# A change to a kernel

A Trainium2 kernel in Tile. Each change is traced through the code before it is run; then its result is given, and at the end why.

## The inputs

The reference program's inputs, by name, type and shape:

~~~text
x: float32 [4096, 64]
adj: float32 [4096, 4096]
L0_gnn_weight: float32 [64, 64]
L0_gnn_bias: float32 [64]
L1_gnn_W: float32 [64, 64]
L1_gnn_b: float32 [64]
L1_gnn_scale: float32 []
L1_gnn_Wq: float32 [64, 64]
L1_gnn_bq: float32 [64]
L1_gnn_scale_q: float32 []
L1_gnn_Wk: float32 [64, 64]
L1_gnn_bk: float32 [64]
L1_gnn_scale_k: float32 []
L1_gnn_att_bias: float32 []
L1_gnn_att_scale: float32 []
L2_gnn_W1: float32 [64, 64]
L2_gnn_wih1: float32 [192, 64]
L2_gnn_whh1: float32 [192, 64]
L2_gnn_bih1: float32 [192]
L2_gnn_bhh1: float32 [192]
L2_gnn_W2: float32 [64, 64]
L2_gnn_wih2: float32 [192, 64]
L2_gnn_whh2: float32 [192, 64]
L2_gnn_bih2: float32 [192]
L2_gnn_bhh2: float32 [192]
L3_gnn_W: float32 [64, 64]
~~~

## The kernel

This version passes the check below. Parts that the changes do not touch are left out, as marked.

~~~python
import math
from contextlib import ExitStack
import concourse.bass as bass
import concourse.tile as tile
from concourse import mybir
from concourse.masks import make_identity
from concourse._compat import with_exitstack
F32 = mybir.dt.float32
BF16 = mybir.dt.bfloat16
I32 = mybir.dt.int32
AF = mybir.ActivationFunctionType
ALU = mybir.AluOpType
AX = mybir.AxisListType
I16 = mybir.dt.int16
F8 = mybir.dt.float8e4
P = 128
D = 64
NH = 2
CW = 512
# ... lines 20 to 22 left out
LN_EPS = 1e-5
# ... lines 24 to 30 left out
def general_kernel(ctx: ExitStack, tc: tile.TileContext, t: dict, out: bass.AP):
    nc = tc.nc
    adjT = t["adjT"]
    N = adjT.shape[0]
    NB = N // P
    HB = NB // NH
    HN = N // NH
    NCH = HN // CW
    const = ctx.enter_context(tc.tile_pool(name="const", bufs=1))
# ... lines 40 to 44 left out
    small = ctx.enter_context(tc.tile_pool(name="small", bufs=16))
    accp = ctx.enter_context(tc.tile_pool(name="acc", bufs=1, space=bass.MemoryType.PSUM))
# ... lines 47 to 62 left out
    X = []
# ... lines 64 to 71 left out
    b0 = load("b0", [D, 1], t["L0_b"])
# ... lines 73 to 80 left out
    w3 = load("w3", [D, D], t["L3_w"])
# ... lines 82 to 96 left out
    after = const.tile([P, P], F32, name="after")
    nc.vector.tensor_scalar(after, diff, 0.0, None, op0=ALU.is_gt)
    tri = const.tile([P, P], BF16, name="tri")
# ... lines 100 to 106 left out
    def stat(name="st"):
        return small.tile([P, HB], F32, tag="st", name=name)
    def rows(s, w=D):
        return bcast(s[:, :, None], [P, HB, w])
    def sumsq(v, w=D):
        sq = nm_tile("sq")
        nc.vector.tensor_tensor(sq[:, :, :w], v, v, ALU.mult)
        s = stat("ss")
        nc.vector.tensor_reduce(s, sq[:, :, :w], AX.X, ALU.add)
        return s
    def recip(v):
        r = stat("rc")
        nc.vector.reciprocal(r, v)
        return r
# ... lines 121 to 124 left out
    def relu_ln(xh, dst):
# ... lines 126 to 128 left out
        xc = nm_tile("xc")
# ... lines 130 to 133 left out
        nc.vector.scalar_tensor_tensor(dst, xc, 0.0, rows(recip(v)), op0=ALU.max, op1=ALU.mult)
# ... lines 135 to 148 left out
    def fm_tile(name="fm", **kw):
        return feat.tile([D + 1, HN], F32, tag=kw.pop("tag", "fm"), name=name, **kw)
    def linear(fm, w, k):
        ps = wkp.tile([P, HB, D], F32, tag="wk", name="ps_l")
# ... lines 153 to 164 left out
    def aggregate(m, lhs, weigh, descending, evac, post):
        pairs = list(range(NB // 2))[::-1] if descending else list(range(NB // 2))
        packed = m == D
        for h in range(NH):
            n_acc = NCH // 2 if packed else NCH
            banks = [accp.tile([P, CW], F32, tag=f"acc{c}", name=f"acc{c}") for c in range(n_acc)]
            if packed:
                accs = [banks[c // 2][(c % 2) * D:(c % 2) * D + D, :] for c in range(NCH)]
            else:
                accs = [bank[:m, :] for bank in banks]
# ... lines 175 to 181 left out
            behind = None
            for i, pair in enumerate(pairs):
# ... lines 184 to 186 left out
                for s in range(NCH // 2):
# ... lines 188 to 190 left out
                    behind = (i, pair, s, rhs)
# ... lines 192 to 199 left out
    def evac_copy(m):
        def evac(h, accs):
            agg[h] = feat.tile([D + 2, HN], F32, tag="agg", name="agg", bufs=2)
            if m == D:
                nc.vector.memset(agg[h][D:D + 1, :], 1.0)
            for c in range(NCH):
                cols = slice(c * CW, (c + 1) * CW)
                if c % 2:
                    nc.vector.tensor_copy(agg[h][:m, cols], accs[c])
                else:
                    nc.scalar.activation(agg[h][:m, cols], accs[c], AF.Copy)
        return evac
    S = {}
    def s_tile(layer, h, w=D):
# ... lines 214 to 218 left out
    def pre0(h):
        hn = nm_tile("h0")
        relu_ln(X[h], hn)
        fm = fm_tile("h0T")
# ... lines 223 to 225 left out
    def weigh0(h, i, pair, s, a):
# ... lines 227 to 229 left out
        cols = slice(s * 1024, (s + 1) * 1024)
        for j in (1, 0):
            first = i == 0 and j == 1
# ... lines 233 to 255 left out
    def post0(h):
        def add(g, n, ps):
            nc.vector.tensor_tensor(X[h][:, g:g + n, :], X[h][:, g:g + n, :], ps, ALU.add)
        to_nm(agg[h], D, D, add)
        pre1(h)
    qT, kT = {}, {}
    def lorentz(fm, w, es, dst, negate_time):
        hs = nm_tile("hs")
        nc.scalar.activation(hs, linear(fm, w, D + 1), AF.Copy)
        tm = stat("tm")
        nc.scalar.activation(tm, hs[:, :, 0], AF.Sigmoid)
        nc.vector.tensor_scalar(tm, tm, es, 1.1, op0=ALU.mult, op1=ALU.add)
        sq = sumsq(hs[:, :, 1:], D - 1)
        nc.vector.tensor_scalar(sq, sq, 1e-8, None, op0=ALU.max)
        r = recip(sq)
        t2 = stat("t2")
        nc.vector.tensor_tensor(t2, tm, tm, ALU.mult)
        nc.vector.scalar_tensor_tensor(t2, t2, -1.0, r, op0=ALU.add, op1=ALU.mult)
        nc.scalar.activation(t2, t2, AF.Sqrt)
        nc.vector.tensor_tensor(dst[:, :, 1:], hs[:, :, 1:], rows(t2, D - 1), ALU.mult)
        nc.vector.tensor_scalar(dst[:, :, 0], tm, -1.0 if negate_time else 1.0, None, op0=ALU.mult)
    def pre1(h):
        hn = nm_tile("h1")
        relu_ln(X[h], hn)
        fm = fm_tile("h1T")
# ... lines 281 to 292 left out
        for g in range(HB // 8):
# ... lines 294 to 296 left out
            cols = slice(g * 1024, (g + 1) * 1024)
            nc.scalar.activation(qT[h][:D, cols], ps[:D, :], AF.Copy)
            nc.vector.tensor_copy(qT[h][D:, cols], ps[:D, :])
    def weigh1(h, i, pair, s, a):
        kb = kT[pair // (HB // 2)][:, (pair % (HB // 2)) * P:(pair % (HB // 2) + 1) * P]
        ws = {}
        for c in (2 * s, 2 * s + 1):
            cols = slice(c * CW, (c + 1) * CW)
# ... lines 305 to 314 left out
    def post1(h):
        sup = nm_tile("sup")
        def take(g, n, ps):
            nc.scalar.activation(sup[:, g:g + n, :], ps, AF.Copy)
        to_nm(agg[h], D, D, take)
        sq = nm_tile("sq1")
        nc.vector.tensor_tensor(sq, sup, sup, ALU.mult)
        s = stat("space")
        nc.vector.tensor_reduce(s, sq[:, :, 1:], AX.X, ALU.add)
        nc.vector.tensor_tensor(s, s, sq[:, :, 0], ALU.subtract)
        abs_at_least(s, 1e-8)
        nc.scalar.activation(s, s, AF.Sqrt)
        nc.vector.tensor_tensor(sup, sup, rows(recip(s)), ALU.mult)
        nc.vector.tensor_tensor(X[h], X[h], sup, ALU.add)
        pre2(h)
    G, GT = {}, {}
    def source2(h, step, g, gT):
        G[step, h], GT[step, h] = g, gT
        to_fm(g, gT)
        nc.vector.tensor_copy(s_tile(2 + step, h), linear(gT, ggc_w[step][0], D))
# ... lines 335 to 338 left out
    def gates(h, step, dst):
        _, wih, whh = ggc_w[step]
        mT, xT, x = agg[h], GT[step, h], G[step, h]
# ... lines 342 to 356 left out
            d = feat.tile([P, 4, D], F32, tag="upd", name="upd", bufs=2)
# ... lines 358 to 361 left out
    def post2a(h):
        g = nm_tile("g1", tag="g1", bufs=2)
        gates(h, 0, g)
        source2(h, 1, g, fm_tile("g1T", tag="kT", bufs=2))
    def post2b(h):
        o = nm_tile("o2")
        gates(h, 1, o)
        nc.vector.tensor_tensor(X[h], X[h], o, ALU.add)
        pre3(h)
    def norm(v):
        s = sumsq(v)
        nc.vector.tensor_scalar(s, s, NORM_EPS2, None, op0=ALU.max)
        nc.scalar.activation(s, s, AF.Sqrt)
        return s
    def artanh(x):
        xc = stat("xc")
        nc.vector.tensor_scalar(xc, x, ARTANH_BOUND, None, op0=ALU.min)
        r = stat("at")
        nc.vector.tensor_scalar(r, xc, -1.0, 1.0, op0=ALU.mult, op1=ALU.add)
        q = recip(r)
        nc.vector.scalar_tensor_tensor(q, xc, 1.0, q, op0=ALU.add, op1=ALU.mult)
        nc.scalar.activation(q, q, AF.Ln)
        nc.vector.tensor_scalar(q, q, 0.5, None, op0=ALU.mult)
        x2 = stat("x2")
        nc.vector.tensor_tensor(x2, xc, xc, ALU.mult)
        p = stat("po")
# ... lines 388 to 390 left out
        nc.vector.scalar_tensor_tensor(p, p, 1.0, xc, op0=ALU.add, op1=ALU.mult)
        low = small.tile([P, HB], I32, tag="low", name="low", bufs=2)
        nc.vector.tensor_scalar(low, xc, 0.25, None, op0=ALU.is_lt)
        nc.vector.copy_predicated(q, low, p)
# ... lines 395 to 399 left out
    def rescale(v, length, n):
        nc.vector.tensor_tensor(length, length, recip(n), ALU.mult)
        nc.vector.tensor_tensor(v, v, rows(length), ALU.mult)
    def pre3(h):
        hn = nm_tile("h3")
        relu_ln(X[h], hn)
        fm = fm_tile("h3T")
        to_fm(hn, fm)
        mx = nm_tile("mx")
        nc.scalar.activation(mx, linear(fm, w3, D), AF.Copy)
        xn = norm(hn)
        mn = norm(mx)
        a = artanh(xn)
        nc.vector.tensor_tensor(a, a, mn, ALU.mult)
        nc.vector.tensor_tensor(a, a, recip(xn), ALU.mult)
        rescale(mx, tanh(a), mn)
        g = sumsq(mx)
        nc.vector.tensor_scalar(g, g, -1.0, 1.0, op0=ALU.mult, op1=ALU.add)
        nc.vector.tensor_scalar(g, g, 1e-15, None, op0=ALU.max)
        g = recip(g)
        nc.vector.tensor_scalar(g, g, 2.0, None, op0=ALU.mult)
        s = s_tile(4, h, D + 2)
        nc.vector.tensor_tensor(s[:, :, :D], mx, rows(g), ALU.mult)
        nc.vector.tensor_scalar(s[:, :, D], g, -1.0, None, op0=ALU.add)
        nc.vector.memset(s[:, :, D + 1], 1.0)
    out_nm = out.rearrange("(b p) d -> p b d", p=P)
    def post3(h):
        v = nm_tile("num")
        den, alpha = stat("den"), stat("alpha")
# ... lines 429 to 433 left out
        sgn = stat("sgn")
# ... lines 435 to 437 left out
        nc.vector.tensor_tensor(v, v, rows(recip(den)), ALU.mult)
        n = norm(v)
# ... lines 440 to 442 left out
        n = norm(v)
# ... lines 444 to 446 left out
        n = norm(v)
        rescale(v, artanh(n), n)
        nc.vector.tensor_scalar(v, v, 0.0, None, op0=ALU.max)
        n = norm(v)
        u = stat("u")
        nc.vector.tensor_copy(u, n)
        rescale(v, tanh(u), n)
        nc.vector.tensor_tensor(X[h], X[h], v, ALU.add)
        nc.sync.dma_start(out_nm[:, h * HB:(h + 1) * HB, :], X[h])
    for h in range(NH):
        pre0(h)
    aggregate(D, lhs_of(0), weigh0, True, evac0, post0)
    aggregate(D, lhs_of(1), weigh1, False, evac_copy(D), post1)
    aggregate(D, lhs_of(2), plain, False, evac_copy(D), post2a)
    aggregate(D, lhs_of(3), plain, False, evac_copy(D), post2b)
    aggregate(D + 2, lhs_of(4), plain, False, evac_copy(D + 2), post3)
NQ = 4
QB = 8
CB = 4
W0 = float(2.0 ** 27)
class Layout:
    def __init__(self):
        self.n = 0
        self.at = {}
        for name, width in (("w0", 2 * D), ("w1", 2 * D), ("wkq", 4 * D), ("gw1", 2 * D), ("gw2", 2 * D),
                            ("w3", 2 * D), ("b1", D), ("bkq", 2 * D), ("b0", 1), ("gb1", 6), ("gb2", 6),
                            ("scales", 5), ("g1", 8 * D), ("g2", 8 * D)):
            self.at[name] = slice(self.n, self.n + width)
            self.n += width
# ... lines 476 to 490 stand in the diff
@with_exitstack
def fast_kernel(ctx: ExitStack, tc: tile.TileContext, t: dict, out: bass.AP, flag: bass.AP):
    nc = tc.nc
    adjT = t["adjT"]
    N = adjT.shape[0]
    NB = N // P
    L = Layout()
    const = ctx.enter_context(tc.tile_pool(name="fconst", bufs=1))
# ... lines 499 to 505 stand in the diff
        return psp.tile([P, CW], F32, tag="one", name=name, bufs=4)
    def two(name):
        return psp.tile([P, 2 * CW], F32, tag="two", name=name, bufs=2)
    def bank(kind, name):
# ... lines 510 to 517 stand in the diff
    W = const.tile([P, L.at["scales"].stop], F32, name="W")
    x_nm = t["x"].rearrange("(b p) d -> p b d", p=P)
    xq = {}
    def load_x(q):
        xq[q] = b2(f"x{q}")
        nc.scalar.dma_start(xq[q], x_nm[:, q * QB:(q + 1) * QB, :])
    load_x(NQ - 1)
    S_.dma_start(W, t["consts"][:, :L.at["scales"].stop])
    for q in range(NQ - 1)[::-1]:
        load_x(q)
    def w(name, a=0, b=None):
        s = L.at[name]
        return W[:, s.start + a:s.stop if b is None else s.start + b]
# ... lines 531 to 533 left out
    G_.iota(diff, pattern=[[-1, P]], base=0, channel_multiplier=1, allow_small_or_imprecise_dtypes=True)
    after = b2("after", (P, P))
    V.tensor_scalar(after, diff, 0.0, None, op0=ALU.is_gt)
    tri = const.tile([P, P], BF16, name="ftri")
    V.scalar_tensor_tensor(tri, ident, -MAX_NEIGH, after, op0=ALU.mult, op1=ALU.add)
    upd = const.tile([P, P], BF16, name="fupd")
    V.tensor_scalar(upd, tri, -1.0, 1.0, op0=ALU.mult, op1=ALU.add)
    both = const.tile([P, D], F32, name="both")
    V.tensor_tensor(both, ident[:, :D], ident[:, D:], ALU.add)
    es = const.tile([P, 3], F32, name="es")
    S_.activation(es, w("scales", 0, 3), AF.Exp)
    att_mul = const.tile([P, 1], F32, name="fatt_mul")
    V.reciprocal(att_mul, w("scales", 4, 5))
    V.tensor_scalar(att_mul, att_mul, 2.0, None, op0=ALU.mult)
    att_add = const.tile([P, 1], F32, name="fatt_add")
    V.tensor_tensor(att_add, att_mul, w("scales", 3, 4), ALU.add)
    gate_b = const.tile([P, 4], F32, name="gate_b")
    for i in (1, 2):
        V.tensor_tensor(gate_b[:, 2 * i - 2:2 * i], w(f"gb{i}", 0, 2), w(f"gb{i}", 3, 5), ALU.add)
# ... lines 553 to 614 stand in the diff
        return HM[layer, q], LO[layer, q]
    def blocks(v):
        return v.rearrange("p (b d) -> p b d", d=D)
    def add_hm(acc, layer, b, c, rhs, first):
        o = like(acc[c], rhs)
        mm(o, HM[layer, b // QB][:, b % QB, :], rhs, start=first, stop=False)
    def add_lo(acc, layer, b, c, rhs, last):
        o = like(acc[c], rhs)[c * D:(c + 1) * D]
        mm(o, LO[layer, b // QB][:, b % QB, :], rhs, start=False, stop=last)
    def evac(acc, bias=None):
        a = [b2(f"agg{c}", (P, CW)) for c in (0, 1)]
        if bias is None:
            S_.activation(a[0], acc[0], AF.Copy)
            V.tensor_copy(a[1], acc[1])
# ... lines 629 to 643 stand in the diff
        yield from relu_ln(xq[q], h)
        fm = b2("h0T", (P, CW))
        yield from transpose4(h, 1, fm)
        yield from split3(blocks((yield from linear4(fm, w("w0"), 1))), W0, *parts(0, q))
    tiles = [(q, b) for q in range(NQ) for b in range(NB)[::-1]]
    loaded = {}
    def load0(n):
        if n < len(tiles):
            q, b = tiles[n]
# ... lines 653 to 659 stand in the diff
            n = q * NB + NB - 1 - b
            a = A8[q][b // 2][:, b % 2, :]
            G_.tensor_copy(a, loaded.pop(n), saturate=False)
            load0(n + 4)
            wt = b2("w", (P, 2 * CW), I16)
# ... lines 665 to 676 stand in the diff
                add_hm(acc, 0, b, c, w0[c], b == NB - 1)
            add_hm(acc, 0, b - 1, 0, w1[0], False)
        def add_second(b, w0, w1):
            add_hm(acc, 0, b - 1, 1, w1[1], False)
            for i, wt in enumerate((w0, w1)):
                for c in (0, 1):
                    add_lo(acc, 0, b - i, c, wt[c], b - i == 0)
# ... lines 684 to 696 stand in the diff
        return acc
    x_spill = {}
    q_spill = {}
    def post0(q, acc):
        X = b2(f"x{q}")
# ... lines 702 to 764 stand in the diff
            q_spill[q, c] = dram.tile([P, CW], F32, name=f"qs{q}_{c}")
            nc.scalar.dma_start(q_spill[q, c], qd)
    qd = {}
    def load1(q):
        if q < NQ:
            qd[q] = [b2("qd", (P, CW)) for _ in range(2)]
            for c in range(2):
                nc.sync.dma_start(qd[q][c], q_spill[q, c])
    def stream1(q):
        acc = [one(f"acc{c}") for c in (0, 1)]
        def weigh(i, c):
            kb = kT[i // 4][:, (i % 4) * P:(i % 4 + 1) * P]
            ps = two("score").rearrange("p (j n) -> p j n", j=2)
            for j in range(2):
                half = slice(j * D, (j + 1) * D)
                mm(ps[:, j, :], kb[half, :], qd[q][c][half, :])
            g = b4p.tile([P, 2, CW], F32, tag="b4", name="sig")
# ... lines 782 to 793 stand in the diff
                weave.finish()
            gs = []
# ... lines 796 to 807 stand in the diff
        X[q] = b2(f"X{q}")
        nc.sync.dma_start(flat(X[q]), x_spill[q])
# ... lines 810 to 832 stand in the diff
        yield from transpose4(g, kind, gT)
        yield from source2(q, 0, gT, kind)
    g_spill = {}
    def source2(q, step, gT, kind):
        g_spill[step, q] = dram.tile([P, CW], F32, name=f"gs{step}_{q}")
# ... lines 838 to 843 stand in the diff
    state = {}
    def load2(step, q):
        lo, hi = slice(0, D), slice(D, P)
        mx = [b2(f"mx{c}", (P, CW)) for c in (0, 1)]
        xT = b2("xT", (P, CW))
        g = g_spill[step, q]
        nc.sync.dma_start(mx[0][lo, :], g[lo, :])
# ... lines 851 to 861 stand in the diff
            if b % 2:
                weave.draw()
    def layer2(step, post):
# ... lines 865 to 883 stand in the diff
        mx, xT = state.pop((step, q))
# ... lines 885 to 893 stand in the diff
            for c in (0, 1):
# ... lines 895 to 927 stand in the diff
    def load_check():
        if todo:
            b, q = todo.pop(0)
            stage = b4p.tile([P, 2 * CW], F32, tag="b4", name="stage")
            nc.sync.dma_start(stage, adjT[b * P:(b + 1) * P, q * 2 * CW:(q + 1) * 2 * CW])
            checked.append((stage, q * NB + b))
    def check(n):
        while n and (todo or checked):
            while todo and len(checked) < 3:
                load_check()
            stage, i = checked.pop(0)
            V.scalar_tensor_tensor(stage, stage, 0.0, stage, op0=ALU.not_equal, op1=ALU.not_equal,
                                   accum_out=odd[:, i:i + 1])
# ... lines 941 to 951 stand in the diff
        r = stat("at", nb)
# ... lines 953 to 960 stand in the diff
        V.tensor_scalar(p, x2, 1.0 / 13, None, op0=ALU.mult)
        for k in (11, 9, 7, 5, 3):
# ... lines 963 to 996 stand in the diff
            v = b2("s3v", (P, CB, D + 1))
            V.tensor_tensor(v[:, :, :D], mx[:, half, :], rows(a[:, half]), ALU.mult)
# ... lines 999 to 1013 stand in the diff
        if u not in dst:
            if (u // 2) % 2 == 0:
                v = [one("acc3") for _ in range(2)]
            else:
                v = two("acc3")
                v = [v[:, :CW], v[:, CW:]]
            dst[u] = [x.rearrange("p (k n) -> p k n", k=2) for x in v]
        for d in range(CB):
            o = dst[u][d // 2][:, d % 2, :W3]
            cols = slice((u % 2) * CW + d * P, (u % 2) * CW + (d + 1) * P)
# ... lines 1024 to 1037 stand in the diff
            check(6)
    def post3(u, banks):
        e = D + 1
        v = b2("num")[:, :CB, :]
        den, alpha = stat("den", CB), stat("alpha", CB)
        n65 = b2("n65", (P, CB, e))
        for k in range(2):
# ... lines 1045 to 1051 stand in the diff
        V.tensor_copy(den, n65[:, :, D])
        V.tensor_scalar(sgn, den, 0.0, 2.0, op0=ALU.is_ge, op1=ALU.mult)
        a = stat("abs", CB)
        V.tensor_scalar(a, den, -1.0, DEN_EPS, op0=ALU.mult, op1=ALU.max)
# ... lines 1056 to 1074 stand in the diff
        nc.sync.dma_start(out_nm[:, u * CB:(u + 1) * CB, :], x)
    for n in range(4):
        load0(n)
    weave.add(pre0(NQ - 1))
# ... lines 1079 to 1089 stand in the diff
        nc.sync.dma_start(gate_w[step], t["consts"][:, L.at[f"g{step + 1}"]])
        layer2(step, post2b if step else post2a)
    layer3()
    weave.finish()
    check(len(todo) + len(checked))
    total = stat("total", 1)
    V.tensor_reduce(total, odd, AX.X, ALU.add)
    flag_ps = one("flag_ps")
    ones = const.tile([P, 1], F32, name="fones")
    V.memset(ones, 1.0)
    mm(flag_ps[:1, :1], total, ones)
    V.tensor_copy(flag, flag_ps[:1, :1])
def pack_consts(given):
# ... lines 1103 to 1105 left out
    def put(name, a, r=0, col=0):
        a = np.asarray(a, np.float32)
        s = L.at[name].start + col
        c[r:r + a.shape[0], s:s + a.shape[1]] = a
    def diag(name, a):
        put(name, a)
        put(name, a, D, a.shape[1])
# ... lines 1113 to 1115 left out
    diag("w3", given("L3_gnn_W"))
    put("b1", np.broadcast_to(given("L1_gnn_b"), (P, D)))
    put("bkq", np.broadcast_to(np.concatenate([given("L1_gnn_bk"), given("L1_gnn_bq")]), (P, 2 * D)))
    put("b0", given("L0_gnn_bias").reshape(D, 1))
    for i, name in enumerate(("scale", "scale_q", "scale_k", "att_bias", "att_scale")):
        put("scales", np.broadcast_to(given("L1_gnn_" + name).reshape(1, 1), (P, 1)), 0, i)
    for i in (1, 2):
        diag(f"gw{i}", given(f"L2_gnn_W{i}"))
        ih, hh = given(f"L2_gnn_wih{i}").T, given(f"L2_gnn_whh{i}").T
        for par in range(2):
            x, m = (0, D) if par == 0 else (D, 0)
            for g, (wm, wx) in enumerate(((0, 0), (1, 1), (None, 2), (2, None))):
                col = (4 * par + g) * D
                if wm is not None:
                    put(f"g{i}", ih[:, wm * D:(wm + 1) * D], m, col)
                if wx is not None:
                    put(f"g{i}", hh[:, wx * D:(wx + 1) * D], x, col)
        for j, name in enumerate(("bih", "bhh")):
# ... lines 1134 to 1137 left out
def kernel(**inputs):
# ... lines 1139 to 1164 left out
    for name, a in host.items():
        arrays[f"in_{name}"] = np.ascontiguousarray(a)
        aps[name] = nc.dram_tensor(f"in_{name}", a.shape, mybir.dt.from_np(a.dtype), kind="ExternalInput").ap()
    out = nc.dram_tensor("out_x", host["x"].shape, F32, kind="ExternalOutput").ap()
    with tile.TileContext(nc) as tc:
        with tc.tile_pool(name="flag", bufs=1) as flagp:
            flag = flagp.tile([1, 1], I32, name="flag")
# ... lines 1172 to 1177 left out
~~~

## The check

Each version is built for the chip and then run in the instruction-level simulator with its race detector on. The run must end, and the outputs must be finite and agree with the reference within bounds. A version can fail by a data race, a semaphore race, a deadlock, NaN or inf, wrong values, a read of memory that it has not written, or a refusal by the build. The simulator fills memory that was never written with NaN and refuses most reads of bytes that still belong to an earlier tile. Tile gives a tile its slot at its first write; tiles of one tag take their slots in the order in which the code first writes them, while other ready work may be reordered; a deadlock over slots is found when the kernel is built. The race detector takes semaphore waits and drains, with what follows from them, as order. Queue order serves between TensorE's matmuls and transposes, except in the row-tile case below; on another engine it does not order a compute instruction's write after an earlier compute instruction's read, whatever the distance. It also counts as data races, when nothing orders them, two engines on one PSUM bank and 32-partition quadrant, reads included; two matmuls from different row tiles of one tiling mode into one bank and quadrant; and two Pool instructions in which different Q7 cores both read or both write the same 16 partitions, the cores being counted from each operand's start partition. A wait on an engine's compute instruction covers its earlier compute instructions. Most reads of SBUF or PSUM bytes last written under another tensor's name are refused, padding included.

## Change 1, to the kernel above

~~~diff
--- before.py
+++ after.py
@@ -476,15 +476,21 @@
 class Weave:
     def __init__(self):
         self.work = []
+        self.room = {}
+        self.width = 1
+    def hop(self, way):
+        for _ in range(self.room.get(way, 1)):
+            yield
     def add(self, work):
         self.work.append(work)
     def draw(self, n=1):
-        while n and self.work:
-            try:
-                next(self.work[0])
-                n -= 1
-            except StopIteration:
-                self.work.pop(0)
+        for _ in range(n):
+            for work in self.work[:self.width]:
+                if next(work, self) is self:
+                    self.work.remove(work)
+    def until(self, key, ready):
+        while key not in ready:
+            self.draw()
     def finish(self):
         while self.work:
             self.draw()
@@ -499,7 +505,7 @@
     b1p = ctx.enter_context(tc.tile_pool(name="fb1", bufs=8))
     b2p = ctx.enter_context(tc.tile_pool(name="fb2", bufs=24))
     b4p = ctx.enter_context(tc.tile_pool(name="fb4", bufs=4))
-    small = ctx.enter_context(tc.tile_pool(name="fsmall", bufs=20))
+    small = ctx.enter_context(tc.tile_pool(name="fsmall", bufs=24))
     psp = ctx.enter_context(tc.tile_pool(name="fps", bufs=1, space=bass.MemoryType.PSUM))
     dram = ctx.enter_context(tc.tile_pool(name="fdram", bufs=1, space=bass.MemoryType.DRAM))
     def one(name):
@@ -510,8 +516,8 @@
         return one(name) if kind == 1 else two(name)[:, :CW]
     def b2(name, shape=(P, QB, D), dtype=F32):
         return b2p.tile(list(shape), dtype, tag="b2", name=name)
-    def stat(name, n=QB):
-        return small.tile([P, QB], F32, tag="st", name=name)[:, :n]
+    def stat(name, n):
+        return small.tile([P, 2 * QB], F32, tag="st", name=name)[:, :n]
     V, S_, G_ = nc.vector, nc.scalar, nc.gpsimd
     ctx.enter_context(tc.manual_schedule())
     weave = Weave()
@@ -553,62 +559,81 @@
     A8 = [[const.tile([P, 2, 2 * CW], F8, name=f"A{q}_{i}") for i in range(NB // 2)] for q in range(NQ)]
     def rows(s, width=D):
         return s[:, :, None].to_broadcast([P, s.shape[1], width])
-    def sumsq(v, width=D, nb=QB):
-        sq = b2("sq")
-        V.tensor_tensor(sq[:, :nb, :width], v, v, ALU.mult)
+    def squares(v, nb=QB):
+        sq = b2("sq")[:, :nb, :v.shape[2]]
+        S_.activation(sq, v, AF.Square)
+        yield from hop("AD")
         s = stat("ss", nb)
-        yield
-        V.tensor_reduce(s, sq[:, :nb, :width], AX.X, ALU.add)
+        V.tensor_reduce(s, sq, AX.X, ALU.add)
         return s
     def recip(v):
         r = stat("rc", v.shape[1])
         V.reciprocal(r, v)
         return r
+    def rsqrt(v, eng):
+        n = v.shape[1]
+        guess = small.tile([P, 2 * QB], I32, tag="st", name="guess")[:, :n]
+        eng.tensor_scalar(guess, v.bitcast(I32), -0.5, float(0x5f3759df), op0=ALU.mult, op1=ALU.add)
+        y = guess.bitcast(F32)
+        for _ in range(3):
+            a = stat("nt", n)
+            eng.tensor_tensor(a, y, y, ALU.mult)
+            if eng is V:
+                V.scalar_tensor_tensor(a, a, -0.5, v, op0=ALU.mult, op1=ALU.mult)
+                z = stat("ny", n)
+                V.scalar_tensor_tensor(z, a, 1.5, y, op0=ALU.add, op1=ALU.mult)
+            else:
+                eng.tensor_tensor(a, a, v, ALU.mult)
+                eng.tensor_scalar(a, a, -0.5, 1.5, op0=ALU.mult, op1=ALU.add)
+                z = stat("ny", n)
+                eng.tensor_tensor(z, a, y, ALU.mult)
+            y = z
+        return y
     def relu_ln(x, dst):
-        m = stat("mean")
+        m = stat("mean", QB)
         V.tensor_reduce(m, x, AX.X, ALU.add)
-        V.tensor_scalar(m, m, 1.0 / D, None, op0=ALU.mult)
+        yield
         xc = b2("xc")
-        yield
-        V.tensor_tensor(xc, x, rows(m), ALU.subtract)
-        yield
-        v = yield from sumsq(xc)
-        V.tensor_scalar(v, v, 1.0 / D, LN_EPS, op0=ALU.mult, op1=ALU.add)
-        S_.activation(v, v, AF.Sqrt)
-        yield
-        yield
-        V.scalar_tensor_tensor(dst, xc, 0.0, rows(recip(v)), op0=ALU.max, op1=ALU.mult)
-        yield
+        V.scalar_tensor_tensor(xc, rows(m), -1.0 / D, x, op0=ALU.mult, op1=ALU.add)
+        yield from hop("DA")
+        v = yield from squares(xc)
+        yield from hop("DG")
+        G_.tensor_scalar(v, v, 1.0 / D, LN_EPS, op0=ALU.mult, op1=ALU.add)
+        r = rsqrt(v, G_)
+        yield from hop("GD")
+        V.scalar_tensor_tensor(dst, xc, 0.0, rows(r), op0=ALU.max, op1=ALU.mult)
+    hop = weave.hop
     def mm(o, lhsT, rhs, start=True, stop=True):
         nc.tensor.matmul(o, lhsT, rhs, start=start, stop=stop, skip_group_check=True)
     def like(o, rhs):
         return o if len(rhs.shape) == 2 else o.rearrange("p (j n) -> p j n", n=rhs.shape[2])
     def transpose4(src, kind, dst):
+        yield from hop("DP")
         ps = bank(kind, "ps_t")
         for j in range(4):
             nc.tensor.transpose(ps[:, j * P:(j + 1) * P], src[:, 2 * j:2 * j + 2, :].rearrange("p t d -> p (t d)"), ident)
-        yield
+        yield from hop("PA")
         S_.activation(dst, ps, AF.Copy)
-        yield
     def linear4(fm, weights, kind):
+        yield from hop("AP")
         ps = bank(kind, "ps_l")
         for j in range(4):
             mm(ps[:, j * P:(j + 1) * P], fm[:, j * P:(j + 1) * P], weights)
-        yield
+        yield from hop("PD")
         return ps
     def flat(v):
         return v.rearrange("p b d -> p (b d)")
     def split3(ps, scale, hm, lo):
         S_.activation(hm[:, :, :D], ps, AF.Copy, scale=scale)
         r = b2("rest")
-        yield
+        yield from hop("AD")
         V.scalar_tensor_tensor(r, ps, scale, hm[:, :, :D], op0=ALU.mult, op1=ALU.subtract)
-        yield
+        yield from hop("DA")
         S_.activation(hm[:, :, D:], r, AF.Copy)
-        yield
+        yield from hop("AD")
         V.tensor_tensor(lo, r, hm[:, :, D:], ALU.subtract)
-        yield
     HM, LO = {}, {}
+    DONE = set()
     def parts(layer, q):
         HM[layer, q] = b2(f"hm{layer}_{q}", (P, QB, 2 * D), BF16)
         LO[layer, q] = b1p.tile([P, QB, D], BF16, tag="b1", name=f"lo{layer}_{q}")
@@ -629,15 +654,16 @@
         else:
             S_.activation(a[0], acc[0], AF.Identity, bias=bias)
             V.tensor_scalar(a[1], acc[1], bias, None, op0=ALU.add)
-        yield
+        yield from hop("AP")
         return a
     def to_nm(a, kind):
         ps = bank(kind, "ps_n")
         for b in range(QB):
             mm(ps[:, b * D:(b + 1) * D], a[b // CB][:, (b % CB) * P:(b % CB + 1) * P], both)
-            if b % 3 == 2:
+            if b == 3:
+                yield from hop("DP")
+            elif b % 2:
                 yield
-        yield
         return blocks(ps)
     def pre0(q):
         h = b2("h0")
@@ -653,7 +679,7 @@
             loaded[n] = b4p.tile([P, 2 * CW], F32, tag="b4", name="stage")
             nc.sync.dma_start(loaded[n], adjT[b * P:(b + 1) * P, q * 2 * CW:(q + 1) * 2 * CW])
     def stream0(q):
-        cnt = two("cnt")
+        cnt = [two(f"cnt{c}")[:, :CW] for c in (0, 1)]
         acc = [one(f"acc{c}") for c in (0, 1)]
         cols = [slice(c * CW, (c + 1) * CW) for c in (0, 1)]
         def turn(b):
@@ -665,12 +691,12 @@
             for c in (0, 1):
                 if b < NB - 1:
                     before = A8[q][(b + 1) // 2][:, (b + 1) % 2, :]
-                    mm(cnt[:, cols[c]], upd, before[:, cols[c]], start=False, stop=False)
-                mm(cnt[:, cols[c]], tri, a[:, cols[c]], start=b == NB - 1, stop=b == 0)
+                    mm(cnt[c], upd, before[:, cols[c]], start=False, stop=False)
+                mm(cnt[c], tri, a[:, cols[c]], start=b == NB - 1, stop=b == 0)
                 if c == 0:
-                    S_.activation(wt[:, cols[c]], cnt[:, cols[c]], AF.Relu, scale=-128.0)
+                    S_.activation(wt[:, cols[c]], cnt[c], AF.Relu, scale=-128.0)
                 else:
-                    V.tensor_scalar(wt[:, cols[c]], cnt[:, cols[c]], -128.0, 0.0, op0=ALU.mult, op1=ALU.max)
+                    V.tensor_scalar(wt[:, cols[c]], cnt[c], -128.0, 0.0, op0=ALU.mult, op1=ALU.max)
             return [wt[:, x].bitcast(BF16) for x in cols]
         def add_first(b, w0, w1):
             for c in (0, 1):
@@ -684,13 +710,15 @@
         behind = None
         for b in range(1, NB, 2)[::-1]:
             w0 = turn(b)
+            weave.draw()
             if behind:
                 add_first(*behind)
-            weave.draw(2)
+            weave.draw()
             w1 = turn(b - 1)
+            weave.draw()
             if behind:
                 add_second(*behind)
-            weave.draw(2)
+            weave.draw()
             behind = (b, w0, w1)
         add_first(*behind)
         add_second(*behind)
@@ -702,63 +730,74 @@
         nc.scalar.dma_start(X, x_nm[:, q * QB:(q + 1) * QB, :])
         a = yield from evac(acc, w("b0"))
         ps = yield from to_nm(a, 1)
+        yield from hop("PD")
         V.tensor_tensor(X, X, ps, ALU.add)
-        yield
         yield from pre1(q, X)
     S1, kT = {}, {}
-    def lorentz(hs, e, outs, sign):
-        tm = stat("tm")
-        S_.activation(tm, hs[:, :, 0], AF.Sigmoid)
-        sq = yield from sumsq(hs[:, :, 1:], D - 1)
+    def lorentz(hs, e):
+        n = len(hs) * QB
+        tm, ss = stat("tm", n), stat("ss", n)
+        for i, h in enumerate(hs):
+            part = slice(i * QB, (i + 1) * QB)
+            sq = b2("sq")[:, :, :D - 1]
+            S_.activation(sq, h[:, :, 1:], AF.Square)
+            S_.activation(tm[:, part], h[:, :, 0], AF.Sigmoid)
+            yield from hop("AD")
+            V.tensor_reduce(ss[:, part], sq, AX.X, ALU.add)
+            V.tensor_scalar(tm[:, part], tm[:, part], e[i], 1.1, op0=ALU.mult, op1=ALU.add)
+        yield from hop("DG")
+        G_.tensor_scalar(ss, ss, 1e-8, None, op0=ALU.max)
+        t2 = stat("t2", n)
+        G_.tensor_tensor(t2, tm, tm, ALU.mult)
+        G_.tensor_scalar(t2, t2, -1.0, None, op0=ALU.add)
+        G_.tensor_tensor(ss, ss, t2, ALU.mult)
+        f = stat("f", n)
+        G_.tensor_tensor(f, t2, rsqrt(ss, G_), ALU.mult)
+        yield from hop("GD")
+        return tm, f
+    def stretch(h, tm, f, o, s, sign):
+        n, k = o.shape[1], o.shape[2]
+        G_.tensor_scalar(o[:, :, :, 0], tm[:, s, None].to_broadcast([P, n, k]), sign, None, op0=ALU.mult)
+        V.tensor_tensor(o[:, :, :, 1:], h[:, s, None, 1:].to_broadcast([P, n, k, D - 1]),
+                        f[:, s, None, None].to_broadcast([P, n, k, D - 1]), ALU.mult)
         yield
-        V.tensor_scalar(tm, tm, e, 1.1, op0=ALU.mult, op1=ALU.add)
-        V.tensor_scalar(sq, sq, 1e-8, None, op0=ALU.max)
-        r = recip(sq)
-        t2 = stat("t2")
-        V.tensor_tensor(t2, tm, tm, ALU.mult)
-        V.scalar_tensor_tensor(t2, t2, -1.0, r, op0=ALU.add, op1=ALU.mult)
-        S_.activation(t2, t2, AF.Sqrt)
-        yield
-        yield
-        for o, s in outs:
-            n, k = o.shape[1], o.shape[2]
-            V.tensor_tensor(o[:, :, :, 1:], hs[:, s, None, 1:].to_broadcast([P, n, k, D - 1]),
-                            t2[:, s, None, None].to_broadcast([P, n, k, D - 1]), ALU.mult)
-            V.tensor_scalar(o[:, :, :, 0], tm[:, s, None].to_broadcast([P, n, k]), sign, None, op0=ALU.mult)
-            yield
     def pre1(q, X):
         h = b2("h1")
         yield from relu_ln(X, h)
         x_spill[q] = dram.tile([P, QB * D], F32, name=f"xs{q}")
-        nc.scalar.dma_start(x_spill[q], flat(X))
+        nc.sync.dma_start(x_spill[q], flat(X))
         fm = b2("h1T", (P, CW))
         yield from transpose4(h, 1, fm)
         hs = b2("hs")
         ps = yield from linear4(fm, w("w1"), 1)
         V.tensor_tensor(hs, blocks(ps), w("b1")[:, None, :].to_broadcast([P, QB, D]), ALU.add)
-        yield
+        yield from hop("DA")
         every = slice(0, QB)
         S1[q] = b2(f"S1_{q}")
-        yield from lorentz(hs, es[:, 0:1], [(S1[q][:, :, None, :], every)], 1.0)
+        tm, f = yield from lorentz([hs], [es[:, 0:1]])
+        yield from stretch(hs, tm, f, S1[q][:, :, None, :], every, 1.0)
         fm = b2("hlT", (P, CW))
         yield from transpose4(S1[q], 1, fm)
         hk, hq = b2("hk"), b2("hq")
+        yield from hop("AP")
         for g in range(2):
             ps = one("ps_kq")
             for j in range(2):
                 mm(ps[:, j * 2 * P:(j + 1) * 2 * P], fm[:, (2 * g + j) * P:(2 * g + j + 1) * P], w("wkq"))
-            yield
+            yield from hop("PD")
             v = ps.rearrange("p (b t d) -> p b t d", t=2, d=D)
             for i, h in enumerate((hk, hq)):
                 V.tensor_tensor(h[:, g * CB:(g + 1) * CB, :], v[:, :, i, :],
                                 w("bkq", i * D, (i + 1) * D)[:, None, :].to_broadcast([P, CB, D]), ALU.add)
-            yield
+        yield from hop("DA")
+        tm, f = yield from lorentz([hk, hq], [es[:, 2:3], es[:, 1:2]])
         y = b2("k")
-        yield from lorentz(hk, es[:, 2:3], [(y[:, :, None, :], every)], 1.0)
+        yield from stretch(hk, tm[:, :QB], f[:, :QB], y[:, :, None, :], every, 1.0)
+        ys = [b2("q", (P, CB, 2, D)) for _ in range(2)]
+        for c in range(2):
+            yield from stretch(hq, tm[:, QB:], f[:, QB:], ys[c], slice(c * CB, (c + 1) * CB), -1.0)
         kT[q] = b2(f"kT{q}", (P, CW))
         yield from transpose4(y, 1, kT[q])
-        ys = [b2("q", (P, CB, 2, D)) for _ in range(2)]
-        yield from lorentz(hq, es[:, 1:2], [(ys[c], slice(c * CB, (c + 1) * CB)) for c in range(2)], -1.0)
         for c in range(2):
             qd = b2("qd", (P, CW))
             yield from transpose4(ys[c].rearrange("p b t d -> p (b t) d"), 1, qd)
@@ -782,12 +821,11 @@
             S_.activation(g, ps, AF.Sigmoid, bias=att_add, scale=att_mul)
             V.tensor_tensor(g, g, A8[q][i][:, :, c * CW:(c + 1) * CW], ALU.mult)
             return g
-        def add(i, gs):
-            for c in (0, 1):
-                for j in range(2):
-                    b = 2 * i + j
-                    mm(acc[c][j * D:(j + 1) * D, :], S1[b // QB][:, b % QB, :], gs[c][:, j, :],
-                       start=i == 0, stop=i == NB // 2 - 1)
+        def add(c, i, gs):
+            for j in range(2):
+                b = 2 * i + j
+                mm(acc[c][j * D:(j + 1) * D, :], S1[b // QB][:, b % QB, :], gs[c][:, j, :],
+                   start=i == 0, stop=i == NB // 2 - 1)
         behind = None
         for i in range(NB // 2):
             if i == NB // 2 - 4:
@@ -796,12 +834,15 @@
             for c in (0, 1):
                 gs.append(weigh(i, c))
                 weave.draw(2 if q == 0 else 1)
-            if behind:
-                add(*behind)
+            for c in (0, 1):
+                if behind:
+                    add(c, *behind)
+                weave.draw(2 if q == 0 else 1)
             behind = (i, gs)
             if i == 8:
                 load1(q + 1)
-        add(*behind)
+        for c in (0, 1):
+            add(c, *behind)
         return acc
     X = {}
     def post1(q, acc, kind):
@@ -810,23 +851,24 @@
         sup = b2("sup")
         a = yield from evac(acc)
         ps = yield from to_nm(a, kind)
+        yield from hop("PA")
+        sq = b2("sq")
+        S_.activation(sq, ps, AF.Square)
         S_.activation(sup, ps, AF.Copy)
-        yield
-        sq = b2("sq")
-        V.tensor_tensor(sq, sup, sup, ALU.mult)
-        yield
-        s = stat("space")
+        yield from hop("AD")
+        s = stat("space", QB)
         V.tensor_reduce(s, sq[:, :, 1:], AX.X, ALU.add)
         V.tensor_tensor(s, s, sq[:, :, 0], ALU.subtract)
-        a = stat("abs")
+        a = stat("abs", QB)
         V.tensor_scalar(a, s, -1.0, 1e-8, op0=ALU.mult, op1=ALU.max)
         V.tensor_tensor(s, s, a, ALU.max)
-        S_.activation(s, s, AF.Sqrt)
-        yield
-        yield
-        V.tensor_tensor(sup, sup, rows(recip(s)), ALU.mult)
+        yield from hop("DG")
+        r = rsqrt(s, G_)
+        yield from hop("GD")
+        V.tensor_tensor(sup, sup, rows(r), ALU.mult)
         yield
         V.tensor_tensor(X[q], X[q], sup, ALU.add)
+        yield
         g = b2("g0")
         yield from relu_ln(X[q], g)
         gT = b2("gT", (P, CW))
@@ -838,6 +880,8 @@
         nc.scalar.dma_start(g_spill[step, q], gT)
         ps = yield from linear4(gT, w(f"gw{step + 1}"), kind)
         yield from split3(blocks(ps), 1.0, *parts(2 + step, q))
+        yield from hop("DP")
+        DONE.add((2 + step, q))
     def a8(q, b):
         v = A8[q][b // 2][:, b % 2, :].rearrange("p (j c n) -> p c j n", c=2, n=P)
         return lambda c: v[:, c]
@@ -851,11 +895,13 @@
         nc.sync.dma_start(mx[1][hi, :], g[hi, :])
         nc.sync.dma_start(xT, g)
         state[step, q] = mx, xT
-    def sum2(acc, layer, q, bs):
-        for b in bs:
+    def sum2(acc, layer, q, bs, checks=0):
+        for i, b in enumerate(bs):
             for c in (0, 1):
                 add_hm(acc, layer, b, c, a8(q, b)(c), b == 0)
             weave.draw()
+            if i % 3 == 0 and checks > i // 3:
+                check(1)
         for b in bs:
             for c in (0, 1):
                 add_lo(acc, layer, b, c, a8(q, b)(c), b == NB - 1)
@@ -865,19 +911,19 @@
         layer = 2 + step
         pieces = [range(k * QB, (k + 1) * QB) for k in range(NQ)]
         accs = {}
-        for q in (0, 1):
-            accs[q] = [one(f"acc{c}") for c in (0, 1)]
-            for bs in pieces[:-1]:
+        for k, bs in enumerate(pieces[:-1]):
+            weave.until((layer, k), DONE)
+            for q in (0, 1):
+                if k == 0:
+                    accs[q] = [one(f"acc{c}") for c in (0, 1)]
                 sum2(accs[q], layer, q, bs)
-        weave.finish()
+        weave.until((layer, NQ - 1), DONE)
         for q in range(NQ):
             load2(step, q)
             if q > 1:
                 accs[q] = [one(f"acc{c}") for c in (0, 1)]
             for bs in pieces[-1:] if q < 2 else pieces:
-                sum2(accs[q], layer, q, bs)
-                if q > 1:
-                    check(5)
+                sum2(accs[q], layer, q, bs, 3)
             weave.add(post(q, accs.pop(q)))
     def gates(q, step, acc):
         lo, hi = slice(0, D), slice(D, P)
@@ -885,9 +931,10 @@
         mt = b2("mt", (P, CW))
         for c, (own, other) in enumerate(((lo, hi), (hi, lo))):
             S_.activation(mt[other, :], acc[c][own, :], AF.Copy)
-            yield
+        yield from hop("AD")
+        for c, (own, other) in enumerate(((lo, hi), (hi, lo))):
             V.tensor_tensor(mx[c][other, :], acc[c][other, :], mt[other, :], ALU.add)
-        yield
+        yield from hop("DP")
         gw, gb = gate_w[step], w(f"gb{step + 1}")
         rz, ih = two("rz"), two("ih")
         for i, o in enumerate((rz[:, :CW], rz[:, CW:], ih[:, CW:], ih[:, :CW])):
@@ -895,33 +942,36 @@
                 k = (4 * c + i) * D
                 mm(o[lo if c == 0 else hi, :], gw[:, k:k + D], mx[c])
             yield
+        yield from hop("PA")
         r, z = b2("r", (P, CW)), b2("z", (P, CW))
         S_.activation(r, rz[:, :CW], AF.Sigmoid, bias=gate_b[:, 2 * step:2 * step + 1])
         S_.activation(z, rz[:, CW:], AF.Sigmoid, bias=gate_b[:, 2 * step + 1:2 * step + 2])
-        yield
+        yield from hop("AD")
         V.scalar_tensor_tensor(r, ih[:, CW:], gb[:, 5:6], r, op0=ALU.add, op1=ALU.mult)
         V.tensor_tensor(r, r, ih[:, :CW], ALU.add)
-        yield
+        yield from hop("DA")
         S_.activation(r, r, AF.Tanh, bias=gb[:, 2:3])
-        yield
+        yield from hop("AD")
         V.tensor_tensor(xT, xT, r, ALU.subtract)
         V.tensor_tensor(xT, xT, z, ALU.mult)
         V.tensor_tensor(xT, xT, r, ALU.add)
-        yield
+        yield from hop("DA")
         S_.activation(xT, xT, AF.Relu)
-        yield
         return xT
     def post2a(q, acc):
         x = yield from gates(q, 0, acc)
-        yield from source2(q, 1, x, 2)
+        yield from source2(q, 1, x, 1 if q < NQ - 1 else 2)
     def post2b(q, acc):
         o = yield from gates(q, 1, acc)
-        ps = two("ps_o")[:, :CW]
+        yield from hop("AP")
+        DONE.add(("gates", q))
+        kind = 1 if q < NQ - 2 else 2
+        ps = bank(kind, "ps_o")
         for j in range(4):
             nc.tensor.transpose(ps[:, j * P:(j + 1) * P], o[:, j * P:(j + 1) * P], ident)
-        yield
+        yield from hop("PD")
         V.tensor_tensor(X[q], X[q], blocks(ps), ALU.add)
-        yield from pre3(q)
+        yield from pre3(q, kind)
     odd = const.tile([P, NQ * NB], F32, name="odd")
     todo = [(b, q) for b in range(NB) for q in range(NQ)]
     checked = []
@@ -941,11 +991,13 @@
             load_check()
             n -= 1
     def norm(v, nb=QB):
-        s = yield from sumsq(v, D, nb)
+        s = yield from squares(v, nb)
+        yield
         V.tensor_scalar(s, s, NORM_EPS2, None, op0=ALU.max)
-        S_.activation(s, s, AF.Sqrt)
-        yield
-        return s
+        r = rsqrt(s, V)
+        n = stat("norm", nb)
+        V.tensor_tensor(n, s, r, ALU.mult)
+        return n, r
     def artanh(x, nb=QB):
         xc = stat("axc", nb)
         V.tensor_scalar(xc, x, ARTANH_BOUND, None, op0=ALU.min)
@@ -953,8 +1005,9 @@
         V.tensor_scalar(r, xc, -1.0, 1.0, op0=ALU.mult, op1=ALU.add)
         q = recip(r)
         V.scalar_tensor_tensor(q, xc, 1.0, q, op0=ALU.add, op1=ALU.mult)
+        yield from hop("DA")
         S_.activation(q, q, AF.Ln)
-        yield
+        yield from hop("AD")
         x2 = stat("x2", nb)
         V.tensor_tensor(x2, xc, xc, ALU.mult)
         p = stat("po", nb)
@@ -963,34 +1016,35 @@
             V.scalar_tensor_tensor(p, p, 1.0 / k, x2, op0=ALU.add, op1=ALU.mult)
         V.scalar_tensor_tensor(p, p, 1.0, xc, op0=ALU.add, op1=ALU.mult)
         V.tensor_scalar(q, q, 0.5, None, op0=ALU.mult)
-        low = small.tile([P, QB], I32, tag="low", name="flow", bufs=2)[:, :nb]
+        low = small.tile([P, 2 * QB], I32, tag="st", name="flow")[:, :nb]
         V.tensor_scalar(low, xc, 0.25, None, op0=ALU.is_lt)
         V.copy_predicated(q, low, p)
         return q
     S3 = {}
-    def pre3(q):
+    def pre3(q, kind):
         hn = b2("h3")
         yield from relu_ln(X[q], hn)
         fm = b2("h3T", (P, CW))
-        yield from transpose4(hn, 2, fm)
-        ps = yield from linear4(fm, w("w3"), 2)
+        yield from transpose4(hn, kind, fm)
+        ps = yield from linear4(fm, w("w3"), kind)
         mx = b2("mxn")
         S_.activation(mx, blocks(ps), AF.Copy)
-        xn = yield from norm(hn)
-        mn = yield from norm(mx)
+        xn, xr = yield from norm(hn)
+        mn, mr = yield from norm(mx)
         a = yield from artanh(xn)
         V.tensor_tensor(a, a, mn, ALU.mult)
-        V.tensor_tensor(a, a, recip(xn), ALU.mult)
+        V.tensor_tensor(a, a, xr, ALU.mult)
         V.tensor_scalar(a, a, TANH_CLAMP, None, op0=ALU.min)
+        yield from hop("DA")
         S_.activation(a, a, AF.Tanh)
-        yield
-        g = stat("gam")
+        yield from hop("AD")
+        g = stat("gam", QB)
         V.tensor_tensor(g, a, a, ALU.mult)
         V.tensor_scalar(g, g, -1.0, 1.0, op0=ALU.mult, op1=ALU.add)
         V.tensor_scalar(g, g, 1e-15, None, op0=ALU.max)
         g = recip(g)
         V.tensor_scalar(g, g, 2.0, None, op0=ALU.mult)
-        V.tensor_tensor(a, a, recip(mn), ALU.mult)
+        V.tensor_tensor(a, a, mr, ALU.mult)
         V.tensor_tensor(a, a, g, ALU.mult)
         for c in range(2):
             half = slice(c * CB, (c + 1) * CB)
@@ -999,15 +1053,17 @@
             V.tensor_scalar(v[:, :, D], g[:, half], -1.0, None, op0=ALU.add)
             s = S3[q, c] = b2(f"S3_{q}_{c}", (P, CB, W3), BF16)
             e = D + 1
-            yield
+            yield from hop("DA")
             S_.activation(s[:, :, :e], v, AF.Copy)
-            yield
+            yield from hop("AD")
             V.tensor_tensor(v, v, s[:, :, :e], ALU.subtract)
-            yield
+            yield from hop("DA")
             S_.activation(s[:, :, e:2 * e], v, AF.Copy)
-            yield
+            yield from hop("AD")
             V.tensor_tensor(s[:, :, 2 * e:3 * e], v, s[:, :, e:2 * e], ALU.subtract)
             G_.memset(s[:, :, 3 * e:], 1.0)
+        yield from hop("DP")
+        DONE.add((4, q))
     out_nm = out.rearrange("(b p) d -> p b d", p=P)
     dst = {}
     def sum3(u, lo, hi):
@@ -1024,14 +1080,18 @@
             for b in range(lo, hi):
                 mm(o, A8[u // 2][b // 2][:, b % 2, cols], S3[b // QB, b % QB // CB][:, b % CB, :],
                    start=b == 0 and d % 2 == 0, stop=b == NB - 1)
-                if b % 8 == 7:
+                if b % 4 == 3:
                     weave.draw()
     def layer3():
         late = NB - QB
         first = (0, 1, 2)
-        for u in first:
-            sum3(u, 0, late)
-        weave.finish()
+        for us in ((0, 1), (2,)):
+            for k in range(NQ - 1):
+                weave.until((4, k), DONE)
+                for u in us:
+                    sum3(u, k * QB, k * QB + QB)
+            weave.until(("gates", NQ - 1), DONE)
+        weave.until((4, NQ - 1), DONE)
         for u in range(2 * NQ):
             sum3(u, late if u in first else 0, NB)
             weave.add(post3(u, dst.pop(u)))
@@ -1045,7 +1105,7 @@
             o, ps = n65[:, 2 * k:2 * k + 2, :], banks[k]
             S_.activation(o, ps[:, :, :e], AF.Copy)
             V.tensor_copy(alpha[:, 2 * k:2 * k + 2], ps[:, :, 3 * e])
-            yield
+            yield from hop("AD")
             V.tensor_tensor(o, o, ps[:, :, e:2 * e], ALU.add)
             V.tensor_tensor(o, o, ps[:, :, 2 * e:3 * e], ALU.add)
         sgn = stat("sgn", CB)
@@ -1056,19 +1116,22 @@
         V.tensor_tensor(den, den, a, ALU.max)
         V.scalar_tensor_tensor(den, sgn, -1.0, den, op0=ALU.add, op1=ALU.mult)
         V.tensor_tensor(v, n65[:, :, :D], rows(recip(den)), ALU.mult)
-        n = yield from norm(v, CB)
+        yield from hop("DA")
+        n, nr = yield from norm(v, CB)
         a = yield from artanh(n, CB)
         V.scalar_tensor_tensor(a, a, 0.5, alpha, op0=ALU.mult, op1=ALU.mult)
         V.tensor_scalar(a, a, ARTANH_MAX, -ARTANH_MAX, op0=ALU.min, op1=ALU.max)
-        V.tensor_tensor(a, a, recip(n), ALU.mult)
+        V.tensor_tensor(a, a, nr, ALU.mult)
         V.tensor_tensor(v, v, rows(a), ALU.mult)
         V.tensor_scalar(v, v, 0.0, None, op0=ALU.max)
-        n = yield from norm(v, CB)
+        yield from hop("DA")
+        n, nr = yield from norm(v, CB)
         th = stat("th", CB)
         V.tensor_scalar(th, n, TANH_CLAMP, None, op0=ALU.min)
+        yield from hop("DA")
         S_.activation(th, th, AF.Tanh)
-        yield
-        V.tensor_tensor(th, th, recip(n), ALU.mult)
+        yield from hop("AD")
+        V.tensor_tensor(th, th, nr, ALU.mult)
         V.tensor_tensor(v, v, rows(th), ALU.mult)
         x = X[u // 2][:, (u % 2) * CB:(u % 2 + 1) * CB, :]
         V.tensor_tensor(x, x, v, ALU.add)
@@ -1079,11 +1142,15 @@
     weave.finish()
     for q in range(NQ - 1)[::-1]:
         weave.add(pre0(q))
+    weave.room = dict(DA=1, DP=2, AP=2, AD=1, DG=1, GD=3)
     for q in range(NQ):
         weave.add(post0(q, stream0(q)))
     load1(0)
+    weave.room = dict(DA=3, DP=4, AP=2, AD=1, DG=3, GD=3)
     for q in range(NQ):
         weave.add(post1(q, stream1(q), 1 if q < NQ - 1 else 2))
+    weave.room = dict(DA=2, DP=3, AP=2, AD=2, PA=2, PD=2, DG=2, GD=5)
+    weave.width = 2
     gate_w = []
     for step in range(2):
         gate_w.append(b2(f"g{step}", (P, 8 * D)))
~~~

### Trace

1. Hunks, in order.
- `Weave`: `hop`, `room`, `width`, `until`; `draw` advances the first `width` generators once per call.
- `small` 20 to 24 slots, each [P, 16].
- `squares` on ScalarE; `rsqrt` by Newton steps on Pool or VectorE; hops in the helpers.
- `to_nm`: yields moved.
- `stream0`: `cnt` becomes two `two` tiles; draws spread out.
- `post0`, `lorentz`, `stretch`, `pre1`: k and q share one chain; the x spill moves to the sync queue.
- `stream1`: `add` per c.
- `post1`: `Square` read from PSUM, `rsqrt` on Pool.
- `source2`, `layer2`: `DONE` and `until`; the accs of q=0 and q=1 are open together.
- `gates`: hops. `post2a`, `post2b`, `pre3`: `kind` by q.
- `norm`, `artanh`, `layer3`, `post3`: follow-on edits.
- Driver: `room` per phase, and `weave.width = 2` before `layer2`.

2. `draw`: `if next(work, self) is self` removes a generator on the call that ends it. The slice `self.work[:self.width]` is a copy, so removal is safe. A successor enters at the next draw. `until` would spin if the list emptied without its key. The keys (2,q), (3,q), (4,q) and ("gates",q) are added by `source2`, `pre3` and `post2b`, each inside a generator already added. That closes.

3. `rsqrt`: can the guess be read under another name? `y = guess.bitcast(F32)` is the same tile, written first by `eng.tensor_scalar(guess, ...)`. Inputs are positive: LN_EPS is added, 1e-8 is a floor, and t2 is at least 1.1²−1. Three Newton steps reach fp32 level. The Pool operands that the change adds are all small-pool or b2 tiles in SBUF, as the Trainium skill's PSUM page requires of GpSimd.

4. PSUM slots. `one` has 4 slots of one bank and `two` has 2 slots of two banks, 8 banks in all. `stream0`: the two `cnt` tiles fill `two`, the accs take two `one` slots, and posts there use kind 1. With width 1, one post runs at a time. `stream1`: scores use `two`, posts 0 to 2 use kind 1, and the `weave.finish()` at i = NB//2−4 empties the list, leaving only post1(3), kind 2, for `layer2`. No overlap is found here.

5. Calls of `gates` with `room = dict(DA=2, DP=3, AP=2, AD=2, PA=2, PD=2, DG=2, GD=5)`, numbered by `next`:
- 1 copies acc on ScalarE; 3 adds on VectorE, the last read of acc.
- 6 to 9 are the four matmul groups i = 0..3: rz is first written at 6, ih at 8.
- 12 is the two Sigmoids, the last reads of rz; 14 is the last read of ih.
- 16 Tanh, 18 VectorE, 20 Relu.

6. `layer2`, step 0. One `sum2` piece draws 8 times in the first loop and 4 in the second: 12. At q=1 post2a(0) gets 12 calls and has read accs[0] at call 3, so accs[2] finds slots. post2a ends at call 33; post2a(1) begins 12 calls behind post2a(0). Its rz starts at the other's call 18, after the release at 14. Both end within the 48 draws of q=2. Step 1 starts with post2a(3) pending: accs[0] takes the two free slots, 12 draws release the old accs[3], then accs[1] follows. This closes.

7. `post2b` continues:
- 22 writes ps_o; 24 adds to X and reduces; 27 Square; 29 reduce; 31 Pool `rsqrt`, then GD=5 to call 35; 36 the output of `relu_ln`.
- `transpose4`: `hop("DP")` at 36, 37, 38; at 39 `ps = bank(kind, "ps_t")` is first written; 41 the ScalarE copy.
- `linear4`: 43 writes ps_l; 45 is its last read.
- The norms, `artanh` and the two S3 halves bring the end to call 78.

8. Can accs[3] of step 1 starve kind-1 posts? Entering q=3, post2b(0) has had 12+48 = 60 calls and post2b(1) 48. Both exceed 45, their last `one` use. While accs[2] and accs[3] hold all four slots, neither needs one. That closes, by three calls.

9. Position of post2b(2). It is added after q=2, third in the list, so it waits. post2b(0) ends at q=3's draw 18 (60+18 = 78). post2b(2) makes call 1 at draw 19 and call 30 at draw 48. post2b(1) ends at draw 30. post2b(3) is added then. `layer3` therefore starts with [post2b(2) at call 30, post2b(3) at 0], width 2, so call x of post2b(3) falls in the same draw as call x+30 of post2b(2), which goes first.

10. `layer3`: `until((4, 0))` is already met. `sum3(0, 0, 8)` takes two `one` slots while accs[3] holds two; it draws 8 times, accs[3] is read at call 3, and then dst[1] takes the other two. That part is sound. `until(("gates", NQ - 1), DONE)` protects the later `two("acc3")` of u=2 from rz and ih.

11. Do post2b(2)'s own banks collide with post2b(3)'s gates? `kind = 1 if q < NQ - 2 else 2` gives q=2 kind 2, so its ps_t is a `two` tile. In draw 9 of `layer3` post2b(2) makes call 39 and writes ps_t. post2b(3) has made calls 1 to 8: rz written at 6 and 7, ih begun at 8, neither read. Both `two` slots are held; ps_t is a third.

12. Can rz be released first? Its only readers are the Sigmoids of post2b(3)'s call 12, draw 12. In draw 11 post2b(2) makes call 41, `S_.activation(dst, ps, AF.Copy)`, on the same engine and earlier in the code. TensorE also has ps_t's transposes ahead of post2b(3)'s i=3 group of call 9, so ih cannot be finished or released either. With the code's order kept, as `tc.manual_schedule()` asks, the transposes wait for the Sigmoids, the Sigmoids stand behind the Copy in ScalarE's queue (strict FIFO in the Trainium skill's PSUM page), and the Copy waits for the transposes. That is a cycle. Moving the Sigmoids ahead of the Copy would open it.

13. Remaining places. LO holds at most LO2 ×4 and LO3 ×4 in 8 slots. b2 at step 0, q=2 is about 21 of 24. In `sum3` at most a few `two` slots are asked for, after the gates. No earlier fault shows.

14. Weighing: the ps_t of post2b(2) inside the rz/ih span of post2b(3) follows from fixed counts (78, 60, 48, 30), so it does not depend on timing. The doubt is whether manual scheduling may reorder ScalarE. The forecast is a slot deadlock, found at the build.

Verdict before the run: it deadlocks (chance of passing: 20 in 100).

### Result

The version deadlocked.

~~~text
DeadlockException: Deadlock detected!
Tile stage_6872 (needed by I-6873, InstDMACopy from kernel.py::982) is waiting for a slot of tag 'b4' of pool 'fb4' (bufs=4); all of that tag's slots are held by stage_6174, stage_6189, stage_6204, stage_6869.
Tile ps_t_6304 (needed by I-6305, InstMatmult from kernel.py::614) is waiting for a slot of tag 'two' of pool 'fps' (bufs=2); all of that tag's slots are held by ih_6283, rz_6282.
If the tiles on a line above must be live at the same time, raise bufs= for their tag or give some of them another tag.
  line 1236, in kernel: with tile.TileContext(nc) as tc:
~~~

## Trying a fix

Steps 11 and 12 found it. `ps_t_6304`, the transpose tile of post2b(2), waits for tag `two` while `rz_6282` and `ih_6283` of post2b(3) hold both slots. The `b4` line likely follows from stalled VectorE checks. post2b(3) must open its gates after post2b(2) has left PSUM.

~~~diff
--- before.py
+++ after.py
@@ -936,4 +936,6 @@
             V.tensor_tensor(mx[c][other, :], acc[c][other, :], mt[other, :], ALU.add)
         yield from hop("DP")
+        while step and q == NQ - 1 and ("banks", q - 1) not in DONE:
+            yield
         gw, gb = gate_w[step], w(f"gb{step + 1}")
         rz, ih = two("rz"), two("ih")
@@ -1030,4 +1032,5 @@
         mx = b2("mxn")
         S_.activation(mx, blocks(ps), AF.Copy)
+        DONE.add(("banks", q))
         xn, xr = yield from norm(hn)
         mn, mr = yield from norm(mx)
~~~

post2b(3) still reads accs[3] at call 3, so dst[1] finds its slots, and then idles until post2b(2) makes call 45 in draw 15 of `layer3`. Only then are rz and ih written, behind the last Copy of ps_l in the code. `until` on the gates still guards dst[2]. New risks are b2 and `small` tiles living longer, estimated below 24 slots each, and faults in `post3` that the deadlock hid. Chance of passing: 77 in 100.

The patched version passed the check.

The run confirms that the build no longer finds a slot cycle and that this delay suffices; the space estimates were not measured, and the patched version was not run on a chip. The patch cures the fault. "must open its gates after" is too strong: ps_t placed after the gates' reads would also do. It gives up the overlap of the last gates with post2b(2)'s `kind` 2 tiles, and its `q == NQ - 1` needs mending if the `kind` rule changes.

## Why change 1 failed

The deciding rule joins the check's account of slots with the code's `tc.manual_schedule()`, whose in-order meaning is inferred: the slots of a tag are taken and each engine runs in program order, and a tag with `bufs=2` cannot serve a third tile while the instructions that would free the first two stand behind that tile's own reader and writers. In the passing kernel `draw` advanced only `self.work[0]`, so one post finished before the next opened its tiles.

On a chip. The build stops while the instructions are being ordered, so no program exists and nothing reaches a chip.

The trace in hindsight. Steps 9, 11 and 12 decided it, and they hold. The doubt of step 14, whether manual scheduling lets the Sigmoids overtake the Copy, is settled: the build found the cycle. Step 13's "about 21 of 24" was an estimate, which the pass of the patched version does not measure, and step 12 inferred the in-order meaning of `tc.manual_schedule()`. The `b4` stages were not foreseen; the patch left their tag alone and the patched version passed, so they likely followed from the same stop. No second fault showed.

To carry over. When a change lets two generators advance together in a hand-ordered kernel, count their calls and check, for each tag they share, whether one asks for a slot while all of them are held, and whether every instruction that would free one waits, through its queue or its data, for the instructions that write or read the waiting tile.
